# A change to a kernel

A Trainium2 kernel in raw Bass for eight cores. Each change is traced through the code before it is run; then its result is given, and at the end why.

## The inputs

From the reference program:

~~~python
kernel_name = 'mk_seq_postln_d1_jaxref_4096_dffe32'
def setup_inputs(seed: int = 0):
    np.random.seed(seed)
    _w = jnp.asarray
    def _L0_attn_setup():
        import jax, jax.numpy as jnp
        import numpy as np
        EMB_DIM = 4096
        N_HEADS = 32
        QKV_DIM = EMB_DIM // N_HEADS
        B, S = (4, 4096)
        key = jax.random.key(seed)
        ks = jax.random.split(key, 7)
        std = 1.0 / np.sqrt(EMB_DIM)
        x = jax.random.normal(ks[0], (B, S, EMB_DIM), dtype=jnp.float32)
        Wq = jax.random.normal(ks[1], (EMB_DIM, QKV_DIM, N_HEADS), dtype=jnp.float32) * std
        bq = jnp.zeros((QKV_DIM, N_HEADS), dtype=jnp.float32)
        Wk = jax.random.normal(ks[2], (EMB_DIM, QKV_DIM, 1), dtype=jnp.float32) * std
        bk = jnp.zeros((QKV_DIM, 1), dtype=jnp.float32)
        Wv = jax.random.normal(ks[3], (EMB_DIM, QKV_DIM, 1), dtype=jnp.float32) * std
        bv = jnp.zeros((QKV_DIM, 1), dtype=jnp.float32)
        return {'x': x, 'Wq': Wq, 'bq': bq, 'Wk': Wk, 'bk': bk, 'Wv': Wv, 'bv': bv}
    _L0_attn_in = _L0_attn_setup()
    def _L0_ffn_setup():
        import jax, jax.numpy as jnp
        import numpy as np
        SCALING = 32.0 / 16.0
        key = jax.random.key(seed)
        ks = jax.random.split(key, 7)
        B, T, D, O, R, E = (4, 2048, 4096, 4096, 16, 8)
        x = jax.random.normal(ks[0], (B, T, D), dtype=jnp.float32)
        base_W = jax.random.normal(ks[1], (O, D), dtype=jnp.float32) * D ** (-0.5)
        base_b = jax.random.normal(ks[2], (O,), dtype=jnp.float32) * 0.01
        router_W = jax.random.normal(ks[3], (2 * E - 1, D), dtype=jnp.float32) * D ** (-0.5)
        router_b = jax.random.normal(ks[4], (2 * E - 1,), dtype=jnp.float32) * 0.01
        A = jax.random.normal(ks[5], (E, R, D), dtype=jnp.float32) * D ** (-0.5)
        Bm = jax.random.normal(ks[6], (E, O, R), dtype=jnp.float32) * R ** (-0.5)
        assigned_idx = 0
        others = [i for i in range(E) if i != assigned_idx]
        expert_map = jnp.array([assigned_idx] * E + others, dtype=jnp.int32)
        return {'x': x, 'base_W': base_W, 'base_b': base_b, 'router_W': router_W, 'router_b': router_b, 'A': A, 'B': Bm, 'expert_map': expert_map}
    _L0_ffn_in = _L0_ffn_setup()
    _d = {
        "L0_attn_x": _L0_attn_in["x"],
        "L0_attn_Wq": _L0_attn_in["Wq"],
        "L0_attn_bq": _L0_attn_in["bq"],
        "L0_attn_Wk": _L0_attn_in["Wk"],
        "L0_attn_bk": _L0_attn_in["bk"],
        "L0_attn_Wv": _L0_attn_in["Wv"],
        "L0_attn_bv": _L0_attn_in["bv"],
        "L0_ffn_base_W": _L0_ffn_in["base_W"],
        "L0_ffn_base_b": _L0_ffn_in["base_b"],
        "L0_ffn_router_W": _L0_ffn_in["router_W"],
        "L0_ffn_router_b": _L0_ffn_in["router_b"],
        "L0_ffn_A": _L0_ffn_in["A"],
        "L0_ffn_B": _L0_ffn_in["B"],
        "L0_ffn_expert_map": _L0_ffn_in["expert_map"],
    }
    _x0 = _d["L0_attn_x"]
    _d["L0_attn_x"] = jax.random.normal(jax.random.fold_in(jax.random.key(seed), 1), (2, 8192, 4096), dtype=_x0.dtype)
    del _x0
    return _d
~~~

## The kernel

This version passes the check below. Parts that the changes do not touch are left out, as marked.

~~~python
from contextlib import ExitStack
import numpy as np
import ml_dtypes
import concourse.bass as bass
import concourse.mybir as mybir
from concourse.bass_utils import run_bass_kernel_spmd
F32 = mybir.dt.float32
BF16 = mybir.dt.bfloat16
I32 = mybir.dt.int32
AF = mybir.ActivationFunctionType
ALU = mybir.AluOpType
AX = mybir.AxisListType
NT = 2048
T = 16
NCH = 32
D = 4096
NHS = 16
HW = 256
SCALE_Q = 1.0 / float(np.sqrt(128.0))
EPS = 1e-5
NQP = 64
AHEAD = 7
SUMMED = 11
NSTEP = 8 * T
ZCOLS = 13 * HW
NJ = 6
def bf(a):
    return np.ascontiguousarray(a).astype(ml_dtypes.bfloat16)
class Sem:
    def __init__(self, nc, st, name):
        self.h = st.enter_context(nc.semaphore(name))
        self.n = 0
    def inc(self, instr, amount=1):
        instr.then_inc(self.h, amount)
        self.n += amount
        return self.n
class Ring:
    def __init__(self, nc, st, name, r):
        self.s = [Sem(nc, st, f"{name}{i}") for i in range(r)]
        self.r = r
        self.i = 0
    def issue(self, eng, out, in_):
        self.s[self.i % self.r].inc(eng.dma_start(out, in_), 16)
        self.i += 1
    def landed(self, eng, i):
        eng.wait_ge(self.s[i % self.r].h, 16 * (i // self.r + 1))
def ahead_order():
    order = [(0, 0), (0, 1), (1, 0), (1, 1)]
    for t in range(2, 12):
        order += [(0, t), (1, t)]
    order += [(0, t) for t in range(12, 16)]
    order += [(1, t) for t in range(12, 16)]
    for h in range(2, AHEAD):
        order += [(h, t) for t in range(T)]
    return order
def gemm_mms(n):
    return 18 + n % 2
def beside_order():
    per = sum(gemm_mms(n) for n in range(NSTEP)) / NSTEP
    total = sum(gemm_mms(n) for n in range(NSTEP)) // NCH
    left = {h: list(range(T)) for h in range(AHEAD, 12)}
    order = []
    h = AHEAD
    for j in range(total):
# ... lines 65 to 74 left out
BESIDE, REST = beside_order()
JOBS = [("z", h, t, False) for h, t in ahead_order()]
NA = len(JOBS)
JOBS += [("z", h, t, o) for h, t, o in BESIDE]
NB = len(JOBS)
AFTER = [("z", 11, t, True) for t in REST[:4]]
# ... lines 81 to 88 left out
NJOB = len(JOBS)
RAW = {(h, t): not o for kind, h, t, o in JOBS if kind == "z"}
FIRST, FINAL = {}, {}
RAWEND = {}
STORE = {}
BY_ACT, BY_DVE, BY_AR = {}, {}, {}
for _k, (_kind, _h, _t, _o) in enumerate(JOBS):
# ... lines 96 to 98 left out
        STORE[_k] = len(STORE)
# ... lines 100 to 103 left out
    elif _kind == "d":
        BY_DVE[_k] = len(BY_DVE)
    else:
        BY_AR[_k] = len(BY_AR)
NSTORE = len(STORE)
SLOT = {h: h % 2 for h in range(14)}
SLOT[14], SLOT[15] = 2, 0
TURN = {}
for _h in range(NHS):
    TURN[_h] = sum(1 for g in range(_h) if SLOT[g] == SLOT[_h])
START = np.concatenate([[0], np.cumsum([gemm_mms(n) for n in range(NSTEP)])]).tolist()
def done_step(k):
    e = (k - NA + 1) * NCH
    return next(n for n in range(NSTEP) if START[n + 1] >= e)
W_BEFORE = {4: 10, 5: 24, 6: 38, 7: 52}
W_TILE = {h: (done_step(FINAL[h - 2]) + 2) // 8 + 1 for h in (9, 10, 11, 12)}
assert max(W_TILE.values()) < T, W_TILE
SUM_AT = {9: W_TILE[9] + 1, 10: W_TILE[10] + 1}
def row_home(t):
    return t if t < 6 else t - 6
SLOTS_U = (4, 10, 16, 22, 28)
SLOTS_V = (8, 20)
def build_program():
    nc = bass.Bass("TRN2", target_bir_lowering=False, dynamic_dma_scratch_size=4096)
    def dram(name, shape, dt=F32, kind="ExternalInput"):
        return nc.dram_tensor(name, shape, dt, kind=kind).ap()
# ... lines 130 to 132 left out
    wv_d = dram("wv", [128, NCH, 128])
# ... lines 134 to 144 left out
    z_d = dram("z", [NT, ZCOLS], BF16, "Internal")
    p = np.arange(128)
    eye = np.eye(128, dtype=np.float32)
# ... lines 148 to 156 left out
    iota_h = nc.inline_tensor(bf(np.tile(io.reshape(1, 120), (128, 1))), "c_iota")
    st = ExitStack()
    with st:
        st.enter_context(nc.allow_low_precision(reason="sums in float32, rounded once as stored"))
        mk = lambda name: Sem(nc, st, name)
        base0 = ((nc.sbuf_base + 31) // 32) * 32
        top = nc.sbuf_usable_end
        mem = {}
        def place(at, *what):
            for name, n, dt in what:
                sz = n * (2 if dt is BF16 else 4)
                mem[name] = nc.alloc_sbuf_tensor_at(name, [128, n], dt, offset=at)
                at += (sz + 31) // 32 * 32
            assert at <= top, (what[-1][0], at, top)
            return at
        at = place(base0, ("xT", T * D, BF16))
        wat = at
        at = place(at, ("w0", NCH * HW, BF16), ("w1", NCH * HW, BF16))
        at = place(at, ("wr", SUMMED * HW, BF16), ("std", T, F32), ("ep2", T, F32),
                   ("bn2", T * 54, F32), ("mv2", 2 * T, F32), ("ln2", T, F32), ("rs2", T, F32), ("nmn", T, F32),
                   ("nm2", T, F32))
        regQ = at
        at = place(regQ, ("qk", T * 256, BF16))
        place(regQ, *[(f"wqs{i}", 2048, BF16) for i in range(4)])
        regT = at
        at = place(regT + 8192, ("wqk", NCH * 258, BF16), ("wv", NCH * 128, BF16),
                   ("biasqk", 256, F32))
        regV = at
        at = place(regV, ("vT", NT, BF16), *[(f"zo{i}", HW, BF16) for i in range(4)])
        b1 = place(regT, ("qe0", 2048, BF16), ("qe1", 2048, BF16), ("p0", 2048, BF16),
                   ("p1", 2048, BF16), ("dmask", 2048, BF16),
                   ("vm0", 512, BF16), ("vm1", 512, BF16),
                   *[(f"km{i}{x}", 128, BF16) for i in range(2) for x in range(2)],
                   ("qm0", 128, BF16), ("qm1", 128, BF16))
        b1 = place(b1, ("nm", 128, BF16), ("nmsw", 128, BF16), ("tq0", 128, BF16),
                   ("tq1", 128, BF16), ("t1q", 128, F32), ("e0", 128, F32), ("e1", 128, F32),
                   ("ou0", 128, F32), ("ou1", 128, F32), ("rc", 64, F32), ("kmx", 1, F32),
                   ("kmn", 1, F32), ("onef", 128, F32), ("oneb", 128, BF16), ("sxb", 128, F32),
                   ("sq", 2048, BF16))
        assert b1 <= regV, (b1, regV)
        place(at, ("sr0", 512, BF16), ("sr1", 512, BF16), ("idm", 128, BF16), ("idf", 128, F32),
              ("sel", 6, F32), ("sxn", T, F32), ("var1", T, F32), ("lnv", T, F32),
              ("rst", T, F32), ("epsc", 1, F32), ("bvc", 1, F32), ("bqc", 1, F32),
# ... lines 200 to 219 left out
        rows = [nc.alloc_sbuf_tensor_at(f"row{t}", [128, D], BF16,
                                        offset=base0 + row_home(t) * D * 2).ap() for t in range(T)]
        y8 = [nc.alloc_sbuf_tensor_at(f"y8_{q}", [128, 512], F32,
                                      offset=base0 + 10 * D * 2 + q * 2048).ap() for q in range(8)]
        pS = [st.enter_context(nc.psum_tensor(f"pS{i}", [128, 1024], F32)).ap() for i in range(2)]
        pN = st.enter_context(nc.psum_tensor("pN", [128, 512], F32)).ap()
        pM = st.enter_context(nc.psum_tensor("pM", [128, 512], F32)).ap()
        pF = [st.enter_context(nc.psum_tensor(f"pF{i}", [128, 512], F32)).ap() for i in range(2)]
# ... lines 228 to 230 left out
        W = [m[f"w{i}"].rearrange("p (c n) -> p c n", c=NCH) for i in range(3)]
        wqk = m["wqk"].rearrange("p (c n) -> p c n", c=NCH)
        wv = m["wv"].rearrange("p (c n) -> p c n", c=NCH)
# ... lines 234 to 236 left out
        vT, WRt, idm, idf = m["vT"], m["wr"], m["idm"], m["idf"]
        QE = [m["qe0"], m["qe1"]]
        PB = [m["p0"], m["p1"]]
        KM = [[m["km00"], m["km01"]], [m["km10"], m["km11"]]]
        QM = [m["qm0"], m["qm1"]]
        low_, high_ = m["sel"][:, 0:1], m["sel"][:, 1:2]
        m4_ = [m["sel"][:, 2 + j:3 + j] for j in range(4)]
        def oT(t):
            return qk[:, t, 0:128]
        def hwT(t):
            return qk[:, t, 128:256]
        def slab(h, lo, hi):
            if h in (13, 14):
                return bass.AP(w12h, (h - 13) * (w12n - NCH * HW) + lo * HW,
                               [[w12n, 128], [HW, hi - lo], [1, HW]])
            return W[SLOT[h]][:, lo:hi, :]
        def w12(c):
            return bass.AP(w12h, c * HW, [[w12n, 128], [w12n - NCH * HW, 2], [1, HW]])
        s_id = mk("s_id"); s_bq = mk("s_bq"); s_bqr = mk("s_bqr"); s_scr = mk("s_scr")
        s_bqk = mk("s_bqk"); s_bv = mk("s_bv"); s_kv = mk("s_kv"); s_one = mk("s_one")
        s_x = [mk(f"s_x{t}") for t in range(T)]
        s_x0 = [mk(f"s_x0_{j}") for j in range(4)]
        s_w = [[mk(f"s_w{i}_{j}") for j in range(4)] for i in range(3)]
        r_wq = Ring(nc, st, "s_wq", 4)
        s_wqr = mk("s_wqr")
        s_wr = mk("s_wr")
        s_eye = mk("s_eye")
        s_g = mk("s_g"); s_ge = mk("s_ge"); s_gd = mk("s_gd"); s_ga = mk("s_ga")
        s_bd = mk("s_bd")
        r_z = Ring(nc, st, "s_z", 4)
        s_q = mk("s_q"); s_qe = mk("s_qe"); s_vq = mk("s_vq"); s_ve = mk("s_ve")
        s_c2 = mk("s_c2"); s_pz = mk("s_pz")
        s_km = mk("s_km"); s_vm = mk("s_vm"); s_qx = mk("s_qx"); s_s = mk("s_s")
        s_ex = mk("s_ex"); s_nd = mk("s_nd"); s_xt = mk("s_xt"); s_tr = mk("s_tr")
        s_dv = mk("s_dv"); s_mn = mk("s_mn"); s_sx = mk("s_sx"); s_ot = mk("s_ot"); s_fold = mk("s_fold")
        s_sq = mk("s_sq"); s_vr = mk("s_vr"); s_vs = mk("s_vs"); s_lnv = mk("s_lnv")
        s_std = mk("s_std"); s_v = mk("s_v")
        s_ar = mk("s_ar"); s_bt = mk("s_bt"); s_c3 = mk("s_c3"); s_b8 = mk("s_b8")
        s_nmx = mk("s_nmx"); s_er = mk("s_er"); s_hw = mk("s_hw"); s_ht = mk("s_ht")
        s_hte = mk("s_hte")
        s_u = mk("s_u"); s_vv = mk("s_vv"); s_ue = mk("s_ue"); s_vve = mk("s_vve")
        s_c = mk("s_c"); s_ct = mk("s_ct"); s_ca = mk("s_ca")
        s_row = [[mk(f"s_row{t}_{i}") for i in range(2)] for t in range(T)]
        s_mv = mk("s_mv"); s_l2 = mk("s_l2"); s_r2 = mk("s_r2"); s_n2 = mk("s_n2")
        s_y = mk("s_y"); s_yv = mk("s_yv"); r_y = Ring(nc, st, "s_yd", 3); r_y8 = Ring(nc, st, "s_y8", 8)
        def w_landed(eng, h, j):
            eng.wait_ge(s_w[SLOT[h]][j].h, 16 * (TURN[h] + 1))
        def evicted(eng, k):
            if k in BY_ACT:
                eng.wait_ge(s_ge.h, BY_ACT[k] + 1)
            elif k in BY_DVE:
                eng.wait_ge(s_gd.h, BY_DVE[k] + 1)
            else:
                eng.wait_ge(s_ga.h, BY_AR[k] + 1)
        def corr_jobs(t):
            if t < 2:
                return range(0)
            return range(min(7 * (t - 2), NJ * T), min(7 * (t - 1), NJ * T))
        with nc.Block() as blk:
            @blk.gpsimd
            def _(g):
                def load_w(h):
                    s = SLOT[h]
                    if h >= 2 and h != 14:
                        before = [x for x in range(h) if SLOT[x] == s][-1]
                        g.wait_ge(s_g.h, FINAL[before] + 1)
                        if before < SUMMED:
                            g.wait_ge(s_wr.h, 4 * (before + 1))
                    for j in range(4):
                        s_w[s][j].inc(g.dma_start(slab(h, 8 * j, 8 * j + 8),
                                                  wt_d[h, :, 8 * j:8 * j + 8, :]), 16)
# ... lines 308 to 312 left out
                s_x[1].inc(g.dma_start(xT[:, 1, :, :], xt_d[1]), 16)
                load_w(1)
                for t in range(2, T):
                    s_x[t].inc(g.dma_start(xT[:, t, :, :], xt_d[t]), 16)
                s_one.inc(g.memset(wqk[:, :, 256:257], 1.0))
                load_w(2)
                for half in range(2):
                    cs = slice(16 * half, 16 * half + 16)
                    s_kv.inc(g.dma_start(wqk[:, cs, 128:256], wk_d[:, cs, :]), 16)
                    s_kv.inc(g.dma_start(wv[:, cs, :], wv_d[:, cs, :]), 16)
                load_w(3)
                for i in range(NQP):
                    for h in W_BEFORE:
                        if W_BEFORE[h] == i:
                            load_w(h)
                    if i >= 4:
                        g.wait_ge(s_wqr.h, i - 3)
                    c, half = i // 2, i % 2
                    r_wq.issue(g, m[f"wqs{i % 4}"], wq_d[c, :, half * 2048:half * 2048 + 2048])
                load_w(8)
                g.wait_ge(s_qe.h, T)
                g.wait_ge(s_ve.h, 4)
                s_pz.inc(g.memset(m["onef"], -1.0 / 128))
# ... lines 336 to 343 left out
                def km(a):
                    if a >= 2:
                        g.wait_ge(s_s.h, 8 * (a - 1))
                    k_ = qk[:, a, 128:256]
                    s_km.inc(g.tensor_scalar(out=KM[a % 2][0], in0=k_, scalar1=low_, scalar2=high_,
                                             op0=ALU.mult, op1=ALU.add))
                    s_km.inc(g.tensor_scalar(out=KM[a % 2][1], in0=k_, scalar1=high_, scalar2=low_,
                                             op0=ALU.mult, op1=ALU.add))
                def vm(H):
                    a, hf = H // 2, H % 2
                    if H >= 2:
                        g.wait_ge(s_nd.h, 4 * (H - 1))
                    dst = bass.AP(mem[f"vm{H % 2}"], 0, [[512, 128], [132, 4], [32, 4], [1, 4]])
                    src = vT[:, a * 128:a * 128 + 128].rearrange(
                        "p (g f s j) -> p f s g j", g=4, f=2, s=4)[:, hf]
                    s_vm.inc(g.tensor_copy(dst, src))
# ... lines 360 to 371 left out
                for half in range(2):
                    cs = slice(16 * half, 16 * half + 16)
                    s_ar.inc(g.dma_start(arw[:, cs, :], ar_d[:, cs, :]), 16)
                s_bt.inc(g.dma_start(m["btb"], bt_d), 16)
                s_b8.inc(g.dma_start(m["bb8"], bb_d.unsqueeze(0).to_broadcast([128, D])), 16)
                load_w(13)
                g.wait_ge(s_ga.h, T)
                g.wait_ge(s_hw.h, T)
                load_w(14)
                load_w(15)
                for i in range(NJ * T):
                    t, j = i // NJ, i % NJ
                    if j == 0:
                        g.wait_ge(s_row[t][0].h, 16)
                    if j == 3:
                        g.wait_ge(s_row[t][1].h, 16)
                    g.wait_ge(s_ct.h, i + 1)
                    piece = rows[t][:, j * 512:j * 512 + 512]
                    s_ca.inc(g.tensor_tensor(piece, m[f"tm{i % 2}"], piece, ALU.add))
            @blk.sync
            def _(sy):
# ... lines 393 to 395 left out
                s_bq.inc(sy.dma_start(m["bqs"], bq_d), 16)
                s_bv.inc(sy.dma_start(m["bvc"], bv_d.unsqueeze(1)), 16)
                sy.wait_ge(s_bqr.h, 1)
                s_scr.inc(sy.dma_start(scr_b.unsqueeze(1), m["bqc"]), 16)
                sy.wait_ge(s_scr.h, 16)
                s_bqk.inc(sy.dma_start(m["biasqk"][:, 0:128],
                                       scr_b.unsqueeze(0).to_broadcast([128, 128])), 16)
                s_bqk.inc(sy.dma_start(m["biasqk"][:, 128:256],
                                       bk_d.unsqueeze(0).to_broadcast([128, 128])), 16)
                def store_z(k):
                    kind, h, t, o = JOBS[k]
                    evicted(sy, k)
                    r_z.issue(sy, z_d[t * 128:t * 128 + 128, h * HW:h * HW + HW],
                              m[f"zo{STORE[k] % 4}"])
                for k in range(NA):
                    store_z(k)
                sy.wait_ge(s_qe.h, T)
                sy.wait_ge(s_ve.h, 4)
                s_c2.inc(sy.dma_start(m["dmask"], dmask_h.ap()), 16)
                for k in range(NA, NB):
                    store_z(k)
                sy.wait_ge(s_nd.h, NSTEP)
# ... lines 418 to 420 left out
                for k in range(NB, NJOB):
                    if k in STORE:
                        store_z(k)
                for i in range(NSTORE - 4, NSTORE):
                    r_z.landed(sy, i)
                def load_row(t):
                    if t < 6:
                        sy.wait_ge(s_vv.h, t + 1)
                    elif t < 12:
                        sy.wait_ge(s_y.h, 8 * (t - 6) + 8)
                    else:
                        sy.wait_ge(s_vv.h, t - 5)
                    r = slice(t * 128, t * 128 + 128)
                    s_row[t][0].inc(sy.dma_start(rows[t][:, 0:1536], z_d[r, 0:1536]), 16)
                    s_row[t][1].inc(sy.dma_start(rows[t][:, 1536:ZCOLS], z_d[r, 1536:ZCOLS]), 16)
                def store_y(t):
                    for q in range(8):
                        dst = y_d[t * 128:t * 128 + 128, q * 512:q * 512 + 512]
                        if t < 12:
                            sy.wait_ge(s_y.h, 8 * t + q + 1)
                            r_y.issue(sy, dst, m[f"yo{(8 * t + q) % 3}"])
                        elif t < T - 1:
                            sy.wait_ge(s_y.h, 8 * t + q + 1)
                            r_y8.issue(sy, dst, y8[q])
                        else:
                            if q % 2 == 0:
                                sy.wait_ge(s_y.h, 8 * t + q // 2 + 1)
                            else:
                                sy.wait_ge(s_yv.h, q // 2 + 1)
                            r_y8.issue(sy, dst, y8[q])
# ... lines 451 to 462 left out
            def _(te):
                def mm(k, c):
                    kind, h, t, o = JOBS[k]
                    out = pF[k % 2]
                    if c == 0:
                        if k < 32 and t > 0:
                            te.wait_ge(s_x[t].h, 16)
                        if k >= 2:
                            evicted(te, k - 2)
                        if o:
                            te.wait_ge(s_fold.h, t + 1)
                        if kind == "ar" and t == 0:
                            te.wait_ge(s_ar.h, 32)
                    if k == 0 and c % 8 == 0:
                        te.wait_ge(s_x0[c // 8].h, 16)
                    if h is not None and k == FIRST[h]:
                        if c % 8 == 0:
                            w_landed(te, h, c // 8)
                        if c == 2 * h:
                            te.wait_ge(s_eye.h, h + 1)
                    if kind == "ar":
                        ins = te.matmul(out[:, 0:143], xT[:, t, c, :], arw[:, c, :],
                                        start=(c == 0), stop=(c == NCH - 1))
                        if c == NCH - 1:
                            s_g.inc(ins)
                        return
                    ins = te.matmul(out[:, 0:HW], xT[:, t, c, :], W[SLOT[h]][:, c, :],
                                    start=(c == 0), stop=(kind == "z" and c == NCH - 1))
                    if c < NCH - 1:
                        return
                    if kind == "d":
                        if t == 0:
                            te.wait_ge(s_bt.h, 16)
                        te.wait_ge(s_hte.h, t + 1)
                        ins = te.matmul(out[:, 0:HW], hwT(t), m["btb"][:, h * HW:h * HW + HW],
                                        start=False, stop=True)
                    s_g.inc(ins)
                for k in range(NA):
                    for c in range(NCH):
                        mm(k, c)
                te.wait_ge(s_kv.h, 64)
                for gq in range(4):
                    bank = pN if gq % 2 == 0 else pM
                    if gq >= 2:
                        te.wait_ge(s_ve.h, gq - 1)
                    for c in range(NCH):
                        ins = te.matmul(bank.rearrange("p (t n) -> p t n", t=4), wv[:, c, :],
                                        xT[:, 4 * gq:4 * gq + 4, c, :],
                                        start=(c == 0), stop=(c == NCH - 1))
                    s_vq.inc(ins)
                te.wait_ge(s_wqr.h, NQP)
                te.wait_ge(s_one.h, 1)
                for t in range(T):
                    if t >= 2:
                        te.wait_ge(s_qe.h, t - 1)
                    for c in range(NCH):
                        ins = te.matmul(pS[t % 2][:, 0:257], xT[:, t, c, :], wqk[:, c, 0:257],
                                        start=(c == 0), stop=(c == NCH - 1))
                    s_q.inc(ins)
# ... lines 522 to 551 left out
                def turn_e(H):
                    te.wait_ge(s_xt.h, H + 1)
                    if H == 0:
                        te.wait_ge(s_id.h, 48)
                        te.wait_ge(s_ve.h, 4)
                    elif H % 2 == 0:
                        te.wait_ge(s_ot.h, H // 2)
                    elif H >= 3:
                        te.wait_ge(s_vs.h, H // 2)
                    else:
                        te.wait_ge(s_dv.h, 1)
                    s_tr.inc(te.transpose(pM[:, 0:128], m[f"e{H % 2}"], idf))
                def mean_o(a):
                    te.wait_ge(s_dv.h, 2 * a + 2)
                    te.wait_ge(s_sx.h, a + 1)
                    te.matmul(pM[:, 0:128], m["onef"], m[f"ou{a % 2}"], start=True, stop=False)
                    s_mn.inc(te.matmul(pM[:, 0:128], m["sxb"], idf, start=False, stop=True))
                def var_x(a, after):
                    te.wait_ge(s_sq.h, a + 1)
                    te.wait_ge(s_dv.h, after)
                    te.matmul(pM, m["oneb"], m["sr0"], start=True, stop=False)
                    s_vr.inc(te.matmul(pM, m["oneb"], m["sr1"], start=False, stop=True))
                def turn_h(t):
                    te.wait_ge(s_hw.h, t + 1)
                    if t >= 1:
                        te.wait_ge(s_hte.h, t)
                    else:
                        te.wait_ge(s_vs.h, T)
                    s_ht.inc(te.matmul(pM[:, 0:128], m[f"hb{t % 2}"], idm, start=True, stop=True))
# ... lines 581 to 675 left out
                def slot(t, q):
                    todo = corr_jobs(t)
                    if q < len(todo):
                        corr(todo[q])
# ... lines 680 to 688 left out
            def _(sc):
                def evict_z(k):
                    sc.wait_ge(s_g.h, k + 1)
                    i = STORE[k]
                    if i >= 4:
                        r_z.landed(sc, i - 4)
                    s_ge.inc(sc.activation(m[f"zo{i % 4}"], pF[k % 2][:, 0:HW], AF.Copy))
                for k in range(NA):
                    evict_z(k)
                sc.wait_ge(s_bv.h, 16)
                for gq in range(4):
                    sc.wait_ge(s_vq.h, gq + 1)
                    bank = pN if gq % 2 == 0 else pM
                    s_ve.inc(sc.activation(vT[:, gq * 512:gq * 512 + 512], bank, AF.Identity,
                                           bias=m["bvc"]))
                def expo(n):
                    sc.wait_ge(s_s.h, n + 1)
                    if n >= 2:
                        sc.wait_ge(s_nd.h, n - 1)
                    for x in range(2):
                        s_ex.inc(sc.activation(PB[n % 2][:, x * 1024:x * 1024 + 1024], pS[x],
                                               AF.Exp, scale=SCALE_Q))
                def deviation(a):
                    sc.wait_ge(s_vs.h, a + 1)
                    s_lnv.inc(sc.activation(m["lnv"][:, a:a + 1], m["var1"][:, a:a + 1], AF.Ln,
                                            bias=m["epsc"], scale=1.0 / D))
                    sc.wait_ge(s_lnv.h, a + 1)
                    s_std.inc(sc.activation(m["std"][:, a:a + 1], m["lnv"][:, a:a + 1], AF.Exp,
                                            scale=0.5))
                    s_std.inc(sc.activation(m["rst"][:, a:a + 1], m["lnv"][:, a:a + 1], AF.Exp,
                                            scale=-0.5))
# ... lines 720 to 729 left out
                def router_exp(t):
                    sc.wait_ge(s_nmx.h, t + 1)
                    s_er.inc(sc.activation(m[f"er{t % 2}"], m[f"lg{t % 2}"], AF.Exp,
                                           bias=m[f"nmx{t % 2}"], accum_out=m[f"sme{t % 2}"]))
                def copy_h(t):
                    sc.wait_ge(s_ht.h, t + 1)
                    s_hte.inc(sc.activation(hwT(t), pM[:, 0:128], AF.Copy))
                deviation(T - 2)
# ... lines 738 to 749 left out
                for t in range(T):
                    sc.wait_ge(s_mv.h, 2 * t + 2)
                    s_l2.inc(sc.activation(m["ln2"][:, t:t + 1], m["mv2"][:, 2 * t + 1:2 * t + 2],
                                           AF.Ln, bias=m["ep2"][:, t:t + 1]))
                    sc.wait_ge(s_l2.h, t + 1)
                    s_r2.inc(sc.activation(m["rs2"][:, t:t + 1], m["ln2"][:, t:t + 1], AF.Exp,
                                           scale=-0.5))
                    sc.wait_ge(s_r2.h, t + 1)
                    s_n2.inc(sc.activation(m["nm2"][:, t:t + 1], m["nmn"][:, t:t + 1], AF.Identity,
                                           scale=m["rs2"][:, t:t + 1]))
                    sc.wait_ge(s_n2.h, t + 1)
                    for q in range(8):
                        if t == T - 1 and q % 2 == 1:
# ... lines 763 to 768 left out
                        else:
                            if t == 12:
                                sc.wait_ge(s_vv.h, 12)
                            else:
                                r_y8.landed(sc, 8 * (t - 13) + q)
# ... lines 774 to 778 left out
            def _(v):
                def put(ins):
                    s_v.inc(ins)
                def own():
                    v.wait_ge(s_v.h, s_v.n)
                def eye(h):
                    w_landed(v, h, (2 * h) // 8)
                    if h == 0:
                        v.wait_ge(s_id.h, 48)
                    if h in (13, 14):
                        at_ = bass.AP(w12h, (h - 13) * (w12n - NCH * HW) + 2 * h * HW,
                                      [[w12n, 128], [HW + 128, 2], [1, 128]])
                    else:
                        at_ = bass.AP(mem[f"w{SLOT[h]}"], 2 * h * HW,
                                      [[NCH * HW, 128], [HW + 128, 2], [1, 128]])
                    s_eye.inc(v.tensor_tensor(at_, at_, idm.unsqueeze(1).to_broadcast([128, 2, 128]),
                                              ALU.add))
                def sum_w(h, j):
                    if j == 0:
                        v.wait_ge(s_eye.h, h + 1)
                        for q in range(4):
                            w_landed(v, h, q)
                    src = W[SLOT[h]][:, :, 64 * j:64 * j + 64].rearrange("p c n -> p n c")
                    s_wr.inc(v.reduce_sum(WRt[:, h * HW + 64 * j:h * HW + 64 * j + 64], src,
                                          axis=AX.X))
                v.memset(m["epsc"], EPS)
                v.wait_ge(s_bq.h, 16)
                s_bqr.inc(v.reduce_sum(m["bqc"], m["bqs"], axis=AX.X))
                for h in range(3):
                    eye(h)
                    for j in range(4):
                        sum_w(h, j)
                eye(3)
                for i in range(NQP):
                    c, half = i // 2, i % 2
                    r_wq.landed(v, i)
                    src = m[f"wqs{i % 4}"].rearrange("p (d h) -> p d h", h=32)
                    s_wqr.inc(v.reduce_sum(wqk[:, c, 64 * half:64 * half + 64], src, axis=AX.X))
                    if i < 4:
                        sum_w(3, i)
                    for h in W_BEFORE:
                        x = i - W_BEFORE[h] - 3
                        if x == 0:
                            eye(h)
                        if 1 <= x <= 4:
                            sum_w(h, x - 1)
                v.wait_ge(s_bqk.h, 32)
                v.wait_ge(s_wqr.h, NQP)
                for t in range(T):
                    v.wait_ge(s_q.h, t + 1)
                    put(v.tensor_scalar(out=m["sxn"][:, t:t + 1], in0=pS[t % 2][:, 256:257],
                                        scalar1=-1.0 / D, scalar2=None, op0=ALU.mult))
                    s_qe.inc(v.tensor_tensor(qk[:, t, :], pS[t % 2][:, 0:256], m["biasqk"],
                                             ALU.add))
                    if t == 3:
                        eye(8)
                    if t in (4, 7, 10, 13):
                        sum_w(8, (t - 4) // 3)
                v.wait_ge(s_qe.h, T)
                v.wait_ge(s_ve.h, 4)
                v.wait_ge(s_c2.h, 16)
                swap = [(x + 16) % 32 for x in range(32)]
                def prep(a):
                    q_, k_ = qk[:, a, 0:128], qk[:, a, 128:256]
                    put(v.tensor_reduce(m["kmx"], k_, axis=AX.X, op=ALU.max, negate=True))
                    put(v.tensor_reduce(m["kmn"], k_, axis=AX.X, op=ALU.min, negate=True))
                    own()
                    put(v.tensor_scalar(out=m["t1q"], in0=q_, scalar1=m["kmx"], scalar2=None,
                                        op0=ALU.mult))
                    own()
                    put(v.scalar_tensor_tensor(m["nm"], q_, m["kmn"], m["t1q"], ALU.mult, ALU.min))
                    own()
                    put(v.stream_shuffle(m["nmsw"], m["nm"], swap))
                    own()
                    put(v.tensor_scalar(out=m["tq0"], in0=m["nmsw"], scalar1=high_, scalar2=None,
                                        op0=ALU.mult))
                    put(v.tensor_scalar(out=m["tq1"], in0=m["nmsw"], scalar1=low_, scalar2=None,
                                        op0=ALU.mult))
                    own()
                    put(v.scalar_tensor_tensor(QM[0], q_, low_, m["tq0"], ALU.mult, ALU.add))
                    put(v.scalar_tensor_tensor(QM[1], q_, high_, m["tq1"], ALU.mult, ALU.add))
                def expand(a, hf):
                    own()
                    if a >= 1:
                        v.wait_ge(s_s.h, 8 * (a - 1) + 4 * hf + 4)
                    s_qx.inc(v.tensor_tensor(
                        QE[hf].rearrange("p (j d) -> p j d", j=16),
                        QM[hf].unsqueeze(1).to_broadcast([128, 16, 128]),
                        m["dmask"].rearrange("p (j d) -> p j d", j=16), ALU.mult))
                def extract(H):
                    e = m[f"e{H % 2}"]
                    v.wait_ge(s_nd.h, 4 * H + 4)
                    put(v.tensor_scalar(out=e, in0=pN[:, 0:128], scalar1=m4_[0], scalar2=None,
                                        op0=ALU.mult))
                    for j in range(1, 4):
                        own()
                        ins = v.scalar_tensor_tensor(e, pN[:, j * 128:j * 128 + 128], m4_[j], e,
                                                     ALU.mult, ALU.add)
                        if j < 3:
                            put(ins)
                        else:
                            s_xt.inc(ins)
# ... lines 881 to 894 left out
                def finish_o(a):
                    v.wait_ge(s_mn.h, a + 1)
                    s_ot.inc(v.tensor_tensor(oT(a), m[f"ou{a % 2}"], pM[:, 0:128], ALU.add))
                def fold(a):
                    v.wait_ge(s_ot.h, a + 1)
                    v.wait_ge(s_g.h, RAWEND[a] + 1)
                    s_fold.inc(v.tensor_tensor(xT[:, a, :, :], xT[:, a, :, :],
                                               oT(a).unsqueeze(1).to_broadcast([128, NCH, 128]),
                                               ALU.add))
# ... lines 904 to 925 left out
                def variance(a):
                    v.wait_ge(s_vr.h, a + 1)
                    own()
                    s_vs.inc(v.scalar_tensor_tensor(
                        m["sq"][:, 0:512].rearrange("p (c n) -> p c n", c=4),
                        pM.rearrange("p (c n) -> p c n", c=4), 1.0,
                        idm.unsqueeze(1).to_broadcast([128, 4, 128]), ALU.mult, ALU.mult,
                        accum_out=m["var1"][:, a:a + 1]))
                    v.wait_ge(s_vs.h, a + 1)
                    put(v.tensor_scalar(out=m["ep2"][:, a:a + 1], in0=m["var1"][:, a:a + 1],
                                        scalar1=EPS / D, scalar2=EPS * EPS, op0=ALU.mult,
                                        op1=ALU.add))
                prep(0)
                expand(0, 0)
                for a in range(T):
                    if a >= 1:
                        extract(2 * a - 1)
                    expand(a, 1)
# ... lines 944 to 1006 left out
                        m["w8"].unsqueeze(2).to_broadcast([128, 8, 16]), ALU.mult, ALU.mult))
                def evict_d(k):
                    kind, h, t, o = JOBS[k]
                    i = STORE[k]
                    v.wait_ge(s_g.h, k + 1)
                    r_z.landed(v, i - 4)
                    if t == 0:
                        v.wait_ge(s_b8.h, 16)
                    zo = m[f"zo{i % 4}"]
                    s_gd.inc(v.scalar_tensor_tensor(zo, m["bb8"][:, h * HW:h * HW + HW],
                                                    m["std"][:, t:t + 1], pF[k % 2][:, 0:HW],
                                                    ALU.mult, ALU.add))
                    v.wait_ge(s_gd.h, t + 1)
                    s_bd.inc(v.bn_stats(bn2[:, t, 36:42], zo))
                extract(2 * T - 1)
                div(2 * T - 1)
# ... lines 1023 to 1051 left out
                def norm(t):
                    own()
                    s_mv.inc(v.bn_aggr(m["mv2"][:, 2 * t:2 * t + 2], bn2[:, t, :]))
                    v.wait_ge(s_mv.h, 2 * t + 1)
                    s_mv.inc(v.tensor_scalar(out=m["nmn"][:, t:t + 1], in0=m["mv2"][:, 2 * t:2 * t + 1],
                                             scalar1=-1.0, scalar2=None, op0=ALU.mult))
                def corr_a(i):
                    t, j = i // NJ, i % NJ
                    v.wait_ge(s_c.h, i + 1)
                    if i >= 2:
                        v.wait_ge(s_ca.h, i - 1)
                    s_ct.inc(v.scalar_tensor_tensor(m[f"tm{i % 2}"], m["bb8"][:, j * 512:j * 512 + 512],
                                                    m["std"][:, t:t + 1], pC[i % 4],
                                                    ALU.mult, ALU.add))
                def corr_b(i):
                    t, j = i // NJ, i % NJ
                    v.wait_ge(s_ca.h, i + 1)
                    put(v.bn_stats(bn2[:, t, 6 * j:6 * j + 6], rows[t][:, j * 512:j * 512 + 512]))
                def end_u(t):
                    v.wait_ge(s_u.h, t + 1)
                    dst = rows[t][:, 13 * HW:15 * HW]
                    s_ue.inc(v.scalar_tensor_tensor(dst, m["bb8"][:, 13 * HW:15 * HW],
                                                    m["std"][:, t:t + 1], pF[t % 2],
                                                    ALU.mult, ALU.add))
                    v.wait_ge(s_ue.h, t + 1)
                    put(v.bn_stats(bn2[:, t, 42:48], dst))
                def end_v(t):
                    v.wait_ge(s_vv.h, t + 1)
                    dst = rows[t][:, 15 * HW:16 * HW]
                    s_vve.inc(v.scalar_tensor_tensor(dst, m["bb8"][:, 15 * HW:16 * HW],
                                                     m["std"][:, t:t + 1], pV[t % 2][:, 0:HW],
                                                     ALU.mult, ALU.add))
                    v.wait_ge(s_vve.h, t + 1)
                    put(v.bn_stats(bn2[:, t, 48:54], dst))
                def home_free(t):
                    if t < 6:
                        v.wait_ge(s_vv.h, t + 1)
                    elif t < 12:
                        v.wait_ge(s_y.h, 8 * (t - 6) + 8)
                    else:
                        v.wait_ge(s_vv.h, t - 5)
# ... lines 1093 to 1134 left out
    wv = np.asarray(inputs["L0_attn_Wv"], np.float32).reshape(128, 32, 128)
# ... lines 1136 to 1153 left out
def kernel(**inputs):
    x, shared = _stage(inputs)
    nc = build_program()
    in_maps = []
    for c in range(8):
        xc = x[c * NT:(c + 1) * NT]
        xt = np.ascontiguousarray(xc.reshape(T, 128, 32, 128).transpose(0, 3, 2, 1))
        in_maps.append(dict(shared, xt=xt.reshape(T, 128, D)))
    res = run_bass_kernel_spmd(nc, in_maps, core_ids=list(range(8)))
    out = np.concatenate([np.asarray(res.results[c]["y"]) for c in range(8)], axis=0)
    out = out.reshape(16384, 32, 128).transpose(0, 2, 1)
    return np.ascontiguousarray(out).reshape(2, 8192, D).astype(np.float32)
~~~

## The check

Each version is built for the chip and then run in the instruction-level simulator with its race detector on. The run must end, and the outputs must be finite and agree with the reference within bounds. A version can fail by a data race, a semaphore race, a deadlock, NaN or inf, wrong values, a read of memory that it has not written, or a refusal by the build. The simulator fills memory that was never written with NaN and refuses most reads of bytes that still belong to an earlier tile.

## Change 1, to the kernel above

~~~diff
--- before.py
+++ after.py
@@ -48,6 +48,7 @@
     order = [(0, 0), (0, 1), (1, 0), (1, 1)]
     for t in range(2, 12):
         order += [(0, t), (1, t)]
+    assert len(order) == 24
     order += [(0, t) for t in range(12, 16)]
     order += [(1, t) for t in range(12, 16)]
     for h in range(2, AHEAD):
@@ -115,7 +116,9 @@
 def done_step(k):
     e = (k - NA + 1) * NCH
     return next(n for n in range(NSTEP) if START[n + 1] >= e)
-W_BEFORE = {4: 10, 5: 24, 6: 38, 7: 52}
+W_BEFORE = {2: 2, 3: 7, 4: 20, 5: 32, 6: 45}
+V_AFTER = {7: 0, 15: 1, 28: 2, 31: 3}
+NZA = 16
 W_TILE = {h: (done_step(FINAL[h - 2]) + 2) // 8 + 1 for h in (9, 10, 11, 12)}
 assert max(W_TILE.values()) < T, W_TILE
 SUM_AT = {9: W_TILE[9] + 1, 10: W_TILE[10] + 1}
@@ -179,6 +182,7 @@
         at = place(regQ, ("qk", T * 256, BF16))
         place(regQ, *[(f"wqs{i}", 2048, BF16) for i in range(4)])
         regT = at
+        place(regT, *[(f"za{i}", HW, BF16) for i in range(NZA)])
         at = place(regT + 8192, ("wqk", NCH * 258, BF16), ("wv", NCH * 128, BF16),
                    ("biasqk", 256, F32))
         regV = at
@@ -253,7 +257,7 @@
         def w12(c):
             return bass.AP(w12h, c * HW, [[w12n, 128], [w12n - NCH * HW, 2], [1, HW]])
         s_id = mk("s_id"); s_bq = mk("s_bq"); s_bqr = mk("s_bqr"); s_scr = mk("s_scr")
-        s_bqk = mk("s_bqk"); s_bv = mk("s_bv"); s_kv = mk("s_kv"); s_one = mk("s_one")
+        s_bqk = mk("s_bqk"); s_bv = mk("s_bv"); s_kv = mk("s_kv"); s_wv = mk("s_wv"); s_one = mk("s_one")
         s_x = [mk(f"s_x{t}") for t in range(T)]
         s_x0 = [mk(f"s_x0_{j}") for j in range(4)]
         s_w = [[mk(f"s_w{i}_{j}") for j in range(4)] for i in range(3)]
@@ -264,6 +268,7 @@
         s_g = mk("s_g"); s_ge = mk("s_ge"); s_gd = mk("s_gd"); s_ga = mk("s_ga")
         s_bd = mk("s_bd")
         r_z = Ring(nc, st, "s_z", 4)
+        r_za = Ring(nc, st, "s_za", NZA)
         s_q = mk("s_q"); s_qe = mk("s_qe"); s_vq = mk("s_vq"); s_ve = mk("s_ve")
         s_c2 = mk("s_c2"); s_pz = mk("s_pz")
         s_km = mk("s_km"); s_vm = mk("s_vm"); s_qx = mk("s_qx"); s_s = mk("s_s")
@@ -276,7 +281,7 @@
         s_hte = mk("s_hte")
         s_u = mk("s_u"); s_vv = mk("s_vv"); s_ue = mk("s_ue"); s_vve = mk("s_vve")
         s_c = mk("s_c"); s_ct = mk("s_ct"); s_ca = mk("s_ca")
-        s_row = [[mk(f"s_row{t}_{i}") for i in range(2)] for t in range(T)]
+        s_row = [[mk(f"s_row{t}_{i}") for i in range(2)] for t in range(6)]
         s_mv = mk("s_mv"); s_l2 = mk("s_l2"); s_r2 = mk("s_r2"); s_n2 = mk("s_n2")
         s_y = mk("s_y"); s_yv = mk("s_yv"); r_y = Ring(nc, st, "s_yd", 3); r_y8 = Ring(nc, st, "s_y8", 8)
         def w_landed(eng, h, j):
@@ -314,13 +319,14 @@
                 load_w(1)
                 for t in range(2, T):
                     s_x[t].inc(g.dma_start(xT[:, t, :, :], xt_d[t]), 16)
-                s_one.inc(g.memset(wqk[:, :, 256:257], 1.0))
-                load_w(2)
+                    if t == 3:
+                        for half in range(2):
+                            cs = slice(16 * half, 16 * half + 16)
+                            s_wv.inc(g.dma_start(wv[:, cs, :], wv_d[:, cs, :]), 16)
                 for half in range(2):
                     cs = slice(16 * half, 16 * half + 16)
                     s_kv.inc(g.dma_start(wqk[:, cs, 128:256], wk_d[:, cs, :]), 16)
-                    s_kv.inc(g.dma_start(wv[:, cs, :], wv_d[:, cs, :]), 16)
-                load_w(3)
+                s_one.inc(g.memset(wqk[:, :, 256:257], 1.0))
                 for i in range(NQP):
                     for h in W_BEFORE:
                         if W_BEFORE[h] == i:
@@ -329,6 +335,7 @@
                         g.wait_ge(s_wqr.h, i - 3)
                     c, half = i // 2, i % 2
                     r_wq.issue(g, m[f"wqs{i % 4}"], wq_d[c, :, half * 2048:half * 2048 + 2048])
+                load_w(7)
                 load_w(8)
                 g.wait_ge(s_qe.h, T)
                 g.wait_ge(s_ve.h, 4)
@@ -382,9 +389,9 @@
                 for i in range(NJ * T):
                     t, j = i // NJ, i % NJ
                     if j == 0:
-                        g.wait_ge(s_row[t][0].h, 16)
+                        g.wait_ge(s_row[t % 6][0].h, 16 * (t // 6 + 1))
                     if j == 3:
-                        g.wait_ge(s_row[t][1].h, 16)
+                        g.wait_ge(s_row[t % 6][1].h, 16 * (t // 6 + 1))
                     g.wait_ge(s_ct.h, i + 1)
                     piece = rows[t][:, j * 512:j * 512 + 512]
                     s_ca.inc(g.tensor_tensor(piece, m[f"tm{i % 2}"], piece, ALU.add))
@@ -405,8 +412,8 @@
                 def store_z(k):
                     kind, h, t, o = JOBS[k]
                     evicted(sy, k)
-                    r_z.issue(sy, z_d[t * 128:t * 128 + 128, h * HW:h * HW + HW],
-                              m[f"zo{STORE[k] % 4}"])
+                    ring, zo = (r_za, f"za{k % NZA}") if k < NA else (r_z, f"zo{(STORE[k] - NA) % 4}")
+                    ring.issue(sy, z_d[t * 128:t * 128 + 128, h * HW:h * HW + HW], m[zo])
                 for k in range(NA):
                     store_z(k)
                 sy.wait_ge(s_qe.h, T)
@@ -421,7 +428,9 @@
                 for k in range(NB, NJOB):
                     if k in STORE:
                         store_z(k)
-                for i in range(NSTORE - 4, NSTORE):
+                for i in range(NA - NZA, NA):
+                    r_za.landed(sy, i)
+                for i in range(NSTORE - NA - 4, NSTORE - NA):
                     r_z.landed(sy, i)
                 def load_row(t):
                     if t < 6:
@@ -431,8 +440,8 @@
                     else:
                         sy.wait_ge(s_vv.h, t - 5)
                     r = slice(t * 128, t * 128 + 128)
-                    s_row[t][0].inc(sy.dma_start(rows[t][:, 0:1536], z_d[r, 0:1536]), 16)
-                    s_row[t][1].inc(sy.dma_start(rows[t][:, 1536:ZCOLS], z_d[r, 1536:ZCOLS]), 16)
+                    s_row[t % 6][0].inc(sy.dma_start(rows[t][:, 0:1536], z_d[r, 0:1536]), 16)
+                    s_row[t % 6][1].inc(sy.dma_start(rows[t][:, 1536:ZCOLS], z_d[r, 1536:ZCOLS]), 16)
                 def store_y(t):
                     for q in range(8):
                         dst = y_d[t * 128:t * 128 + 128, q * 512:q * 512 + 512]
@@ -497,12 +506,10 @@
                         ins = te.matmul(out[:, 0:HW], hwT(t), m["btb"][:, h * HW:h * HW + HW],
                                         start=False, stop=True)
                     s_g.inc(ins)
-                for k in range(NA):
-                    for c in range(NCH):
-                        mm(k, c)
-                te.wait_ge(s_kv.h, 64)
-                for gq in range(4):
+                def values(gq):
                     bank = pN if gq % 2 == 0 else pM
+                    if gq == 0:
+                        te.wait_ge(s_wv.h, 32)
                     if gq >= 2:
                         te.wait_ge(s_ve.h, gq - 1)
                     for c in range(NCH):
@@ -510,6 +517,12 @@
                                         xT[:, 4 * gq:4 * gq + 4, c, :],
                                         start=(c == 0), stop=(c == NCH - 1))
                     s_vq.inc(ins)
+                for k in range(NA):
+                    for c in range(NCH):
+                        mm(k, c)
+                    if k in V_AFTER:
+                        values(V_AFTER[k])
+                te.wait_ge(s_kv.h, 32)
                 te.wait_ge(s_wqr.h, NQP)
                 te.wait_ge(s_one.h, 1)
                 for t in range(T):
@@ -689,18 +702,27 @@
             def _(sc):
                 def evict_z(k):
                     sc.wait_ge(s_g.h, k + 1)
-                    i = STORE[k]
-                    if i >= 4:
-                        r_z.landed(sc, i - 4)
-                    s_ge.inc(sc.activation(m[f"zo{i % 4}"], pF[k % 2][:, 0:HW], AF.Copy))
-                for k in range(NA):
-                    evict_z(k)
-                sc.wait_ge(s_bv.h, 16)
-                for gq in range(4):
+                    if k < NA:
+                        zo = m[f"za{k % NZA}"]
+                        if k >= NZA:
+                            r_za.landed(sc, k - NZA)
+                    else:
+                        i = STORE[k] - NA
+                        zo = m[f"zo{i % 4}"]
+                        if i >= 4:
+                            r_z.landed(sc, i - 4)
+                    s_ge.inc(sc.activation(zo, pF[k % 2][:, 0:HW], AF.Copy))
+                def evict_v(gq):
+                    if gq == 0:
+                        sc.wait_ge(s_bv.h, 16)
                     sc.wait_ge(s_vq.h, gq + 1)
                     bank = pN if gq % 2 == 0 else pM
                     s_ve.inc(sc.activation(vT[:, gq * 512:gq * 512 + 512], bank, AF.Identity,
                                            bias=m["bvc"]))
+                for k in range(NA):
+                    evict_z(k)
+                    if k in V_AFTER:
+                        evict_v(V_AFTER[k])
                 def expo(n):
                     sc.wait_ge(s_s.h, n + 1)
                     if n >= 2:
@@ -804,24 +826,22 @@
                 v.memset(m["epsc"], EPS)
                 v.wait_ge(s_bq.h, 16)
                 s_bqr.inc(v.reduce_sum(m["bqc"], m["bqs"], axis=AX.X))
-                for h in range(3):
-                    eye(h)
+                eye(0)
+                eye(1)
+                for h in range(2):
                     for j in range(4):
                         sum_w(h, j)
-                eye(3)
                 for i in range(NQP):
+                    for h in W_BEFORE:
+                        if W_BEFORE[h] == i:
+                            eye(h)
                     c, half = i // 2, i % 2
                     r_wq.landed(v, i)
                     src = m[f"wqs{i % 4}"].rearrange("p (d h) -> p d h", h=32)
                     s_wqr.inc(v.reduce_sum(wqk[:, c, 64 * half:64 * half + 64], src, axis=AX.X))
-                    if i < 4:
-                        sum_w(3, i)
                     for h in W_BEFORE:
-                        x = i - W_BEFORE[h] - 3
-                        if x == 0:
-                            eye(h)
-                        if 1 <= x <= 4:
-                            sum_w(h, x - 1)
+                        if 0 <= i - W_BEFORE[h] < 4:
+                            sum_w(h, i - W_BEFORE[h])
                 v.wait_ge(s_bqk.h, 32)
                 v.wait_ge(s_wqr.h, NQP)
                 for t in range(T):
@@ -830,11 +850,17 @@
                                         scalar1=-1.0 / D, scalar2=None, op0=ALU.mult))
                     s_qe.inc(v.tensor_tensor(qk[:, t, :], pS[t % 2][:, 0:256], m["biasqk"],
                                              ALU.add))
-                    if t == 3:
+                    if t == 2:
+                        eye(7)
+                    if t == 10:
                         eye(8)
-                    if t in (4, 7, 10, 13):
-                        sum_w(8, (t - 4) // 3)
+                    if t in (3, 5, 7, 9):
+                        sum_w(7, (t - 3) // 2)
+                    if t in (11, 13, 15):
+                        sum_w(8, (t - 11) // 2)
                 v.wait_ge(s_qe.h, T)
+                for i in range(NA - NZA, NA):
+                    r_za.landed(v, i)
                 v.wait_ge(s_ve.h, 4)
                 v.wait_ge(s_c2.h, 16)
                 swap = [(x + 16) % 32 for x in range(32)]
@@ -937,6 +963,7 @@
                                         op1=ALU.add))
                 prep(0)
                 expand(0, 0)
+                sum_w(8, 3)
                 for a in range(T):
                     if a >= 1:
                         extract(2 * a - 1)
@@ -1007,7 +1034,7 @@
                         m["w8"].unsqueeze(2).to_broadcast([128, 8, 16]), ALU.mult, ALU.mult))
                 def evict_d(k):
                     kind, h, t, o = JOBS[k]
-                    i = STORE[k]
+                    i = STORE[k] - NA
                     v.wait_ge(s_g.h, k + 1)
                     r_z.landed(v, i - 4)
                     if t == 0:
~~~

### Trace

1. Hunks in order.
   - The first adds `assert len(order) == 24`.
   - `W_BEFORE` becomes heads 2 to 6, and `V_AFTER` and `NZA = 16` are new.
   - `za0..za15` are placed at `regT`.
   - New `s_wv` and ring `r_za` of 16; `s_row` shrinks to 6 pairs.
   - gpsimd: `wv` loads after `s_x[3]`, the `s_one` memset moves, heads 2 and 3 load inside the NQP loop, `load_w(7)` comes after it, and row waits use `t % 6`.
   - sync: `store_z` picks `za` or `zo`, with tail waits on both rings; `load_row` uses `t % 6`.
   - tensor: `values(gq)` (pN/pM) runs between jobs, and the `s_kv` target becomes 32.
   - scalar: `evict_z` picks `za`/`zo`, and `evict_v` is interleaved.
   - vector: `eye`/`sum_w` are rescheduled, `r_za` waits precede prep, `sum_w(8, 3)` follows `expand(0, 0)`, and `evict_d` is renumbered.

2. The assert: `order` starts with 4 entries, and t = 2..11 adds 2 each, giving 24. It holds. Full list: 24 + 4 + 4 + 5·16 = 112 = NA. The first 32 jobs are heads 0 and 1. k = 4, 5 are t = 2; k = 14, 15 are t = 7; k = 22, 23 are t = 11; k = 24..27 are (0,12..15); k = 28..31 are (1,12..15). So FINAL[0] = 27, FINAL[1] = 31, FINAL[2] = 47.

3. `V_AFTER`: `values(0)` follows k = 7, when tiles 0..3 have been waited for (`s_x0`, then `te.wait_ge(s_x[t].h, 16)`). `values(1)` follows k = 15, tiles up to 7. `values(2)` and `values(3)` follow k = 28 and 31; tile 15 was waited at k = 27. `values(2)` waits `s_ve >= 1` before reusing pN, and `values(3)` waits `s_ve >= 2` for pM. ACT runs `evict_v` at the same places in its stream. `s_wv` counts 2·16 = 32 and `s_kv` now 32. No bank is shared with pF.

4. Addresses of `za`. `place(regQ, ("qk", T * 256, BF16))` takes 4096·2 = 8192 bytes, so regT = regQ + 8192. `za` takes 16·512 = 8192 bytes: regT to regT + 8192, ending exactly where `wqk` begins. Is the range free until `qe0`/`qe1` take it?
   The line just above `regT` is `place(regQ, *[(f"wqs{i}", 2048, BF16) for i in range(4)])`, whose return value is dropped. Each `wqs` is 4096 bytes, so the four span regQ to regQ + 16384. `wqs0` and `wqs1` lie over `qk`. `wqs2` is regT to regT + 4096, and `wqs3` is regT + 4096 to regT + 8192.
   The 8192-byte gap before `wqk` was the room for these two staging buffers. Hence za0..za7 are the bytes of `wqs2` and za8..za15 those of `wqs3`.

5. Does time separate them? `wqs` writes are by `r_wq.issue(g, m[f"wqs{i % 4}"], ...)`, reads by the DVE `reduce_sum(wqk..., src)`. `za` writes are by ACT at every k < 112, reads by the sync `store_z`.
   First trip on gpsimd: i = 0, 1 fill `wqs0` and `wqs1`. At i = 2, `load_w(2)` waits `s_g >= FINAL[0] + 1 = 28` and `s_wr >= 4`; then the DMA into `wqs2` is issued, and at i = 3 the one into `wqs3`. No wait on `s_ge` or `r_za` precedes either.
   ACT evicts job 27 into `za11` (27 % 16) after the same `s_g >= 28`. `za11` lies in `wqs3`. So the DMA for i = 3 and the ACT write of `za11` both hang off the same PE increment, with nothing ordering one against the other. The store of `za11` to `z_d`, and those of jobs 24 to 31, are likewise not waited for by gpsimd.

6. Middle trip: job 32 (head 2) needs `s_eye >= 3`, and `eye(2)` runs on DVE at i = 2 just before `reduce_sum` of `wqs2`. Once job 32 finishes, ACT writes `za0`. Its waits are `s_g >= 33` and `r_za.landed(sc, 16)`; neither mentions `s_wqr` or `r_wq`. So ACT's write of `za0` is unordered with the DVE read of `wqs2` at i = 2 and with the DMA of i = 6.
   Last trips: `load_w(6)` at i = 45 waits FINAL[4] = 79, so the loop to i = 63 runs beside jobs 80 and on, which rotate over all 16 `za` slots. The overlap lasts the whole loop, and either side's data may be destroyed: a query weight sum or a z tile. The Trainium skill's overview says that engines run in parallel and synchronize only through semaphores; queue order on ACT, Pool and SP gives nothing across them.

7. Could the later release waits cover it? `for i in range(NA - NZA, NA): r_za.landed(v, i)` stands after the query projection and protects `qe0`/`qe1` in `expand`. It comes far after `s_wqr` reaches 64. It does not cover step 5.

8. Deadlock in the new schedule: `load_w(3)` at i = 7 waits `s_g >= 32` and `s_wr >= 8`, both from work before the DVE loop's needs. `load_w(4)` at i = 20 waits job 47 and `s_wr >= 12`, given by `sum_w(2)` at i = 2..5. `load_w(6)` waits `s_wr >= 20`, given by head 4 at i = 20..23. `load_w(8)` waits `s_wr >= 28` (head 6, i = 45..48). `eye(7)` at t = 2 needs `load_w(7)`: job 95 and `s_wr >= 24`, both past. The order of `s_eye` stays 0, 1, 2, ..., 8. No cycle appears.

9. Ring renumbering: in the ahead jobs STORE[k] = k on the printed order, 112/16 = 7 laps, and `r_za.landed(sc, k - NZA)` guards reuse among `za` themselves. Later `STORE[k] - NA` starts `zo` at 0, and `evict_d` uses the same base. This closes.

10. `s_row`: `load_row(6)` waits `s_y >= 8`, after row 0 was consumed; `load_row(12)` waits `s_vv >= 7`. Targets 16, 32, 48 follow `t // 6 + 1`. The unit code behind `s_vv` is left out, so the row 6 to 12 order is not fully visible.

11. Other moves: the memset writes column 256 and the K DMA columns 128..255, disjoint. `sum_w(8, 3)` reads slot 0 with head 8, whose replacement (head 10) waits `s_wr >= 36`, the count reached only after that instruction.

12. Weighing: the sharing of `wqs2`/`wqs3` with `za0..za15` is met first, at the i = 3 staging load against job 27's eviction and store, and at `za0` against the i = 2 reduction. It needs no lucky schedule, since no semaphore path joins the pairs. Corrupted values may also follow, but the race detector should report the unordered accesses first. The forecast is a data race in SBUF.

Verdict before the run: it fails with a data race (chance of passing: 3 in 100).

### Result

The version failed with a data race.

~~~text
RaceCondition: Single-core race (core 0)
WRITE(wqs2_58) without proper synchronization with prior op READ(za0_60) that updates s_za0 to 32, but this WRITE only waited on s_za0 >= 16. Both are SDMA packets (numbered per (queue, engine) ring, over the whole run, in the order their producers registered them): prior is packets on HWDGE queue of SP (qSPDynamicHW) engines 0,1,2,3,4,5,6,7,8,9,10,11,12,13,14,15 (#24 on engine 0); current is packets on SWDGE queue 0 (qPoolDynamic) engines 0,1,2,3,4,5,6,7,8,9,10,11,12,13,14,15 (#37 on engine 0): different DMA queues, and nothing but a waited semaphore orders packets across queues. Remedy: wait [cut]
Prior Instruction I-817 :  SP DMACopy out=[dt.bfloat16@z_set+3407872:[[3328, 128], [1, 256]]] in=[dt.bfloat16@za0_60_set:[[256, 128], [1, 256]]] queue=qSPDynamicHW mode=Copy oob_is_err=True cce_op=AluOpType.bypass single_packet=False ant_dge_precooked=True  update:S[s_za0]+=16
Current Instruction I-227 :  PL DMACopy out=[dt.bfloat16@wqs2_58_set:[[2048, 128], [1, 2048]]] in=[dt.float32@wq_set+524288:[[4096, 128], [1, 2048]]] queue=qPoolDynamic mode=Copy oob_is_err=True cce_op=AluOpType.bypass single_packet=False ant_dge_precooked=False  update:S[s_wq2]+=16
~~~

## Trying a fix

Steps 4 and 5 found this fault. The write is I-227, source offset 524288, hence i = 2 into `wqs2`; the read is I-817, storing job 16 from `za0` at row 1024. The store raises `s_za0` to 32; the write's known bound is 16. The message is cut at the remedy. Staging must leave the `za` bytes: two buffers fit over `qk`.

~~~diff
--- before.py
+++ after.py
@@ -181,5 +181,5 @@
         regQ = at
         at = place(regQ, ("qk", T * 256, BF16))
-        place(regQ, *[(f"wqs{i}", 2048, BF16) for i in range(4)])
+        place(regQ, *[(f"wqs{i}", 2048, BF16) for i in range(2)])
         regT = at
         place(regT, *[(f"za{i}", HW, BF16) for i in range(NZA)])
@@ -262,5 +262,5 @@
         s_x0 = [mk(f"s_x0_{j}") for j in range(4)]
         s_w = [[mk(f"s_w{i}_{j}") for j in range(4)] for i in range(3)]
-        r_wq = Ring(nc, st, "s_wq", 4)
+        r_wq = Ring(nc, st, "s_wq", 2)
         s_wqr = mk("s_wqr")
         s_wr = mk("s_wr")
@@ -332,8 +332,8 @@
                         if W_BEFORE[h] == i:
                             load_w(h)
-                    if i >= 4:
-                        g.wait_ge(s_wqr.h, i - 3)
+                    if i >= 2:
+                        g.wait_ge(s_wqr.h, i - 1)
                     c, half = i // 2, i % 2
-                    r_wq.issue(g, m[f"wqs{i % 4}"], wq_d[c, :, half * 2048:half * 2048 + 2048])
+                    r_wq.issue(g, m[f"wqs{i % 2}"], wq_d[c, :, half * 2048:half * 2048 + 2048])
                 load_w(7)
                 load_w(8)
@@ -838,5 +838,5 @@
                     c, half = i // 2, i % 2
                     r_wq.landed(v, i)
-                    src = m[f"wqs{i % 4}"].rearrange("p (d h) -> p d h", h=32)
+                    src = m[f"wqs{i % 2}"].rearrange("p (d h) -> p d h", h=32)
                     s_wqr.inc(v.reduce_sum(wqk[:, c, 64 * half:64 * half + 64], src, axis=AX.X))
                     for h in W_BEFORE:
~~~

`wqs0` and `wqs1` now fill exactly regQ to regT, so no staging byte meets `za0..za15`. Reuse at i waits for i - 1 reductions, the last being that of i - 2. Head loads precede the staging load of their trip and need only earlier sums, so no cycle appears. SBUF does not grow. The risk left is a hidden fault, chiefly the shared `s_row` semaphores, whose loading order rests on left-out lines. Chance of passing: 83 in 100.

The patched version passed the check.

The run confirms that the reported race is gone and that the patch builds and passes in the simulator; it was not run on a chip. The patch cures the fault by separating the bytes. It gives up two of four staging buffers, so Pool can load less far ahead. The forecast's "need only earlier sums" is false: `load_w` also waits `s_g` for `FINAL[before] + 1`. Keeping the shared bytes would need waits both ways between staging and `za`; that was not run.

## Why change 1 failed

The rule that decides the case comes from the Trainium skill's DMA page: nothing orders DMAs across engines, and a completion semaphore gives order once its full count is waited for. A wait for an earlier lap of a ring says nothing of the store that follows. Before the change the z tiles went to `zo0..zo3`, behind `vT` and clear of every `wqs`, so no wait between the two was needed. A chip could store weight bytes as z (not run).

The trace in hindsight. Step 4 decided it, by adding up `regQ`, `regT` and the `wqs` sizes; step 5 showed the missing order. Step 12 has a false statement: "is met first, at the i = 3 staging load against job 27's eviction and store". The i = 2 load into `wqs2` comes earlier on the Pool queue and already overlaps the store of job 16 from `za0`, which is the reported pair. The eviction and reduction overlaps of steps 5 and 6 are the same fault, and the patched version lacks them. Step 10 rests on left-out unit code; the patched version keeps those lines and passed in the simulator.

To carry over. When a change places new buffers at a base address, list every buffer that spans those bytes, including those from a `place` call whose result is dropped, and find the wait that separates each pair in time.
